# A change to a kernel

A Trainium2 kernel in raw Bass. Each change is traced through the code before it is run; then its result is given, and at the end why.

## The inputs

From the reference program:

~~~python
kernel_name = 'mk_lm_tower_d1_tok_ids2048_r4_6b1248'
_drawn_inputs = setup_inputs
def setup_inputs(seed: int=0):
    np.random.seed(seed)
    _w = jnp.asarray
    def _rec_inputs():
        import jax
        import jax.numpy as jnp
        _rk = jax.random.key(seed)
        x = jax.random.randint(jax.random.fold_in(_rk, 1), (4, 1024), 0, 168, jnp.int32)
        return x
    x = _rec_inputs()
    def _L0_tok_setup():
        import jax, jax.numpy as jnp
        import numpy as np
        NUM_SLOTS = 168
        NUM_CATS = 512
        BATCH, SEQ = (128, 200)
        key = jax.random.key(seed)
        k1, k2 = jax.random.split(key)
        inputs_hour = jax.random.randint(k1, (BATCH, SEQ), 0, NUM_SLOTS)
        catid_time_matrix = jax.random.normal(k2, (NUM_SLOTS, NUM_CATS), dtype=jnp.float32)
        return {'inputs_hour': inputs_hour, 'catid_time_matrix': catid_time_matrix}
    _L0_tok_all = _L0_tok_setup()
    _L0_tok_in = {k: v for k, v in _L0_tok_all.items() if k in ('catid_time_matrix',)}
    del _L0_tok_all
    def _L0_attn_setup():
        import jax, jax.numpy as jnp
        import numpy as np
        import math
        NUM_HEADS = 16
        key = jax.random.key(seed)
        ks = jax.random.split(key, 5)
        B, S, D = (2, 512, 512)
        scale = 1.0 / math.sqrt(D)
        return {'x': jax.random.normal(ks[0], (B, S, D), dtype=jnp.float32), 'Wq': jax.random.normal(ks[1], (D, D), dtype=jnp.float32) * scale, 'Wk': jax.random.normal(ks[2], (D, D), dtype=jnp.float32) * scale, 'Wv': jax.random.normal(ks[3], (D, D), dtype=jnp.float32) * scale, 'Wp': jax.random.normal(ks[4], (D, D), dtype=jnp.float32) * scale}
    _L0_attn_all = _L0_attn_setup()
    _L0_attn_in = {k: v for k, v in _L0_attn_all.items() if k in ('Wq', 'Wk', 'Wv', 'Wp')}
    del _L0_attn_all
    def _L0_ffn_setup():
        import jax, jax.numpy as jnp
        import numpy as np
        B, S, D_IN, D_OUT = (4, 512, 512, 512)
        EPS = 1e-10
        key = jax.random.key(seed)
        kx, kw, kb = jax.random.split(key, 3)
        x = jax.random.normal(kx, (B, S, D_IN), dtype=jnp.float32)
        weight = jax.random.normal(kw, (D_OUT, D_IN), dtype=jnp.float32) * 0.02
        bias = jax.random.normal(kb, (D_OUT,), dtype=jnp.float32) * 0.02
        return {'x': x, 'weight': weight, 'bias': bias}
    _L0_ffn_all = _L0_ffn_setup()
    _L0_ffn_in = {k: v for k, v in _L0_ffn_all.items() if k in ('weight', 'bias')}
    del _L0_ffn_all
    return {'x': x, 'L0_tok_catid_time_matrix': _L0_tok_in['catid_time_matrix'], 'L0_attn_Wq': _L0_attn_in['Wq'], 'L0_attn_Wk': _L0_attn_in['Wk'], 'L0_attn_Wv': _L0_attn_in['Wv'], 'L0_attn_Wp': _L0_attn_in['Wp'], 'L0_ffn_weight': _L0_ffn_in['weight'], 'L0_ffn_bias': _L0_ffn_in['bias']}
def setup_inputs(seed=0):
    import zlib
    import numpy as np
    out = dict(_drawn_inputs(seed))
    spreads = {}
    factors = {}
    for name, (base, spread) in spreads.items():
        noise = np.random.default_rng([zlib.crc32(name.encode()), seed]).standard_normal(out[name].shape)
        drawn = base * np.exp(spread * noise) if base else spread * noise
        out[name] = jnp.asarray(drawn.astype(out[name].dtype))
    for name, factor in factors.items():
        out[name] = (out[name] * factor).astype(out[name].dtype)
    return out
~~~

## The kernel

This version passes the check below. Parts that the changes do not touch are left out, as marked.

~~~python
from contextlib import ExitStack
import concourse.bass as bass
from concourse import mybir
ALU = mybir.AluOpType
ACT = mybir.ActivationFunctionType
AX = mybir.AxisListType
F32 = mybir.dt.float32
F16 = mybir.dt.float16
BF16 = mybir.dt.bfloat16
I32 = mybir.dt.int32
U32 = mybir.dt.uint32
ABSMAX = bass.bass_isa.ReduceOp.absmax
RADD = bass.bass_isa.ReduceOp.add
P = 128
LN_EPS = 1e-5
QUANT_EPS = 1e-10
NEG = -1e30
EXPONENT = 0x7F800000
X_SCALE = 1024.0
def lm_tower_kernel(nc, ids, table, wq_t, wk_t, wv_t, wp_t, wf_t, bias, out, probs_dram):
    B, S = ids.shape
    T, D = table.shape
    H = 16
    HD = D // H
    TB = T - P
    NT = B * S // P
    TPB = S // P
    PAIRS = NT // 2
    KC = D // P
    HG = 3
    NG = -(-H // HG)
    SLOTS = 2 * NG
    UH = 4
    GU = H // UH
# ... lines 35 to 37 left out
    LW, LT, LA = 1, 3, 4
    O_AT = (LA + NG - 1, LA + NG + 1)
    OT_AT = O_AT[1] + 1
    OL_AT = OT_AT + 1
    H_AT = {OL_AT + 1: range(0, 6), OL_AT + 2: range(6, 12)}
    N_AT = OL_AT + 3
    ST_AT = N_AT + 1
    XN_AT = ST_AT + 1
    XT_AT = XN_AT + 1
    XL_AT = XT_AT + 1
    Y_AT = {XL_AT + 1: range(0, 2), XL_AT + 2: range(2, 8)}
    B_AT = XL_AT + 1
    OUT_AT = XL_AT + 3
    BY_DVE = (5,)
    WP_AT, WF_AT = (0, 6), (0, 8)
    MASK_AT = ((1, 0), (1, 2), (2, 0))
    COUNTS_AHEAD = 12
    G_AT = (7, 10, 11, 11)
    PEELED = 3
    INV_SQRT = float(HD) ** -0.5
    ctx = ExitStack()
    with ctx:
        def sb(name, shape, dt):
            return ctx.enter_context(nc.sbuf_tensor(name, shape, dt))
        def sem(name):
            return ctx.enter_context(nc.semaphore(name))
        def pb(name):
            return ctx.enter_context(nc.psum_tensor(name, [P, 512], F32))
        tbl = sb("tbl", [P, 2, D], F32)
        wq = sb("wq", [P, KC, D], F32)
        wk = sb("wk", [P, KC, D], F32)
        wv = sb("wv", [P, KC, D], F32)
        wp = sb("wp", [P, KC, D], F32)
# ... lines 71 to 91 left out
        amax = sb("amax", [P, 4, 2], F32)
# ... lines 93 to 97 left out
        up = sb("up", [P, 4], F32)
# ... lines 99 to 103 left out
        khi = sb("khi", [P, KC, T], F16)
        klo = sb("klo", [P, KC, T], F16)
        kstack = sb("kstack", [P, H, T], F16)
        v_a = sb("v_a", [P, H, V1], F32)
        v_b = sb("v_b", [TB, H, V1], F32)
        v_rest = sb("v_rest", [HG * TB, NG, HG * V1], F32)
        wp_s = wq
        packed = ids_row[:].bitcast(F16).rearrange("p (w c n) -> p w c n", w=4, c=KC)
        wp_hi, wp_lo, wneg, wtern = (packed[:, i] for i in range(4))
        wabs = sb("wabs", [P, 1], F32)
        wsum = sb("wsum", [P, 1], F32)
        thr = sb("thr", [P, 4], F32)
        oh_row = sb("oh_row", [P, 2, B * S], F16)
# ... lines 117 to 121 left out
        NW, NWT = 3, 3
# ... lines 123 to 126 left out
        W = sb("W", [P, NW, HG, T], F32)
        WC = sb("WC", [P, NW, HG * T], F32)
        WT = sb("WT", [P, NWT, 4, P], F32)
# ... lines 130 to 133 left out
        o_hi, o_lo, x_hi, x_lo = (parts[:, i] for i in range(4))
# ... lines 135 to 144 left out
        sc = [pb("sc0"), pb("sc1")]
        ring = [pb("ring0"), pb("ring1")]
        av = [pb("av0"), pb("av1")]
        tl = [pb("tl0"), pb("tl1")]
        s_tbl, s_ids_row, s_ids_col, s_bias = sem("tbl_in"), sem("ids_row_in"), sem("ids_col_in"), sem("bias_in")
        s_wq, s_wk, s_wv, s_wp, s_wf = (sem(f"w{n}_in") for n in "qkvpf")
        s_const, s_zero, s_nmax, s_exp0, s_rsum = (sem(n) for n in ("const_set", "zero_set", "nmax_set", "exp0_done", "rsum_set"))
        s_probs, s_pdram, s_st0, s_var0, s_rstd0, s_lnt = (sem(n) for n in ("probs_set", "probs_stored", "st0_set", "var0_set", "rstd0_set", "lnt_set"))
        s_lntt_ps, s_lntt, s_q_ps, s_k_ps, s_v_ps = (sem(n) for n in ("lntT_psum", "lntT_set", "q_psum", "k_psum", "v_psum"))
        s_amax, s_gmax, s_kmax, s_up, s_downs, s_down = (sem(n) for n in ("amax_set", "gmax_set", "kmax_set", "up_set", "downs_set", "down_set"))
        s_qs, s_qhi, s_qlo = (sem(n) for n in ("qs_set", "qhi_set", "qlo_set"))
        s_ks, s_khi, s_klo, s_kst = (sem(n) for n in ("ks_set", "khi_set", "klo_set", "kstack_in"))
        s_va, s_vb, s_vrest = (sem(n) for n in ("va_set", "vb_set", "vrest_in"))
        s_wps, s_wphi, s_wplo = (sem(n) for n in ("wps_set", "wphi_set", "wplo_set"))
        s_wabs, s_wsum, s_thr, s_wneg, s_wtern = (sem(n) for n in ("wabs_set", "wsum_set", "thr_set", "wneg_set", "wtern_set"))
        s_ohrow, s_ohcol, s_ohsum, s_cnt_ps, s_cnt, s_mask = (sem(n) for n in ("ohrow_set", "ohcol_set", "ohsum_set", "count_psum", "count_set", "mask_set"))
        s_ring_in, s_ring_out = sem("ring_filled"), sem("ring_evacuated")
        s_score, s_nb, s_e = (sem(n) for n in ("scores_ready", "shift_ready", "exp_ready"))
        s_wpool, s_wdve = sem("weighted_by_pool"), sem("weighted_by_dve")
        s_q4 = [sem(f"q4_in{u}") for u in range(GU)]
        s_av, s_now, s_mnow = sem("attended"), sem("count_now_set"), sem("mask_now_set")
        s_rden, s_o, s_ot, s_ohi, s_olo = (sem(n) for n in ("rden_set", "o_ready", "oT_psum", "ohi_ready", "olo_ready"))
        s_h, s_h2, s_st, s_mv, s_vs, s_rstd, s_h2b = (sem(n) for n in ("h_psum", "h2_ready", "stats_ready", "meanvar_ready", "varscaled", "rstd_ready", "h2b_ready"))
        s_xn, s_xt, s_xhi, s_xlo, s_y, s_out = (sem(n) for n in ("xn_ready", "xT_psum", "xhi_ready", "xlo_ready", "y_psum", "out_ready"))
# ... lines 169 to 171 left out
        ids_flat = ids.rearrange("b s -> (b s)")
        def known(p):
            return p.__class__ is int
        def group_behind(p, j, lag):
            back = (j - lag) // SLOTS
            q, jj = p + back, (j - lag) % SLOTS
            if known(p) and not 0 <= q < PAIRS:
                return None
            return q, jj
        def tile_behind(p, j, at):
            if (j - at) % NG:
                return None
            d = (j - at) // NG
            q, s = p + d // 2, d % 2
            if known(p) and not 0 <= q < PAIRS:
                return None
            return q, s
        def gkey(p, j, more=0):
            return p * SLOTS + (j + more)
        def nkey(p, s, more=0):
            return p * 2 + (s + more)
        def wait(eng, s, value):
            if not known(value) or value > 0:
                eng.wait_ge(s, value)
        assert all(G_AT[u] > NG + (UH * u + UH - 1) // HG - 1 for u in range(GU))
        def units_after(j):
            return [u for u in range(GU) if G_AT[u] == j]
        def by_dve(jj):
            return jj % NG in BY_DVE
        DVE_SLOTS = [jj for jj in range(SLOTS) if by_dve(jj)]
        POOL_SLOTS = [jj for jj in range(SLOTS) if not by_dve(jj)]
        def wait_weighted(eng, q, jj):
            if by_dve(jj):
                eng.wait_ge(s_wdve, (q * len(DVE_SLOTS) + (DVE_SLOTS.index(jj) + 1)) * 2)
            else:
                eng.wait_ge(s_wpool, (q * len(POOL_SLOTS) + (POOL_SLOTS.index(jj) + 1)) * 2)
# ... lines 208 to 211 left out
        PER_PAIR = len(uses)
        def ring_index(p, kind, i):
            if known(p) and p < 0:
                return i
            at = uses.index((kind, i))
            if known(p) and p >= PAIRS - 1:
                lost = (GU if p == PAIRS else 0) + sum(k == "g" for k, _ in uses[:at]) * (p == PAIRS - 1)
                return GU - LT + PER_PAIR * p + at - lost
            return p * PER_PAIR + (GU - LT + at)
        def ring_bank(kind, i):
            return (GU - LT + uses.index((kind, i))) % 2
        def ring_of_group(p, j):
            return ring_index(p + (j + LT) // SLOTS, "t", (j + LT) % SLOTS)
        assert PER_PAIR % 2 == 0
        def bank_at(p, kind, i):
            if known(p):
                return ring[ring_index(p, kind, i) % 2]
            return ring[ring_bank(kind, i)]
        def weight(eng, ops, q, jj, c, done):
            n = len(heads[jj % NG])
            eng.wait_ge(s_e, gkey(q, jj, 1))
            if not known(q) or gkey(q, jj) >= NW:
                eng.wait_ge(s_ring_in, ring_of_group(q + (jj - NW) // SLOTS, (jj - NW) % SLOTS) + 1)
            w = W[:, jj % NW, 0:n, :]
            wide = WC[:, jj % NW, 0:n * P].rearrange("p (a t) -> p a t", a=n)
            rest = WC[:, jj % NW, n * P:n * T].rearrange("p (a t) -> p a t", a=n)
            ops.tensor_tensor(wide, w[:, :, 0:P], c[:, :, 0:P].to_broadcast([P, n, P]), ALU.mult).then_inc(done, 1)
            ops.tensor_tensor(rest, w[:, :, P:T], c[:, :, P:T].to_broadcast([P, n, TB]), ALU.mult).then_inc(done, 1)
        block = ctx.enter_context(nc.Block())
        @block.sync
        def _(sp):
            sp.dma_start(tbl[:, 0, :], table[0:P, :]).then_inc(s_tbl, 16)
            sp.dma_start(tbl[0:TB, 1, :], table[P:T, :]).then_inc(s_tbl, 16)
            sp.dma_start(ids_col[:], ids_flat.rearrange("(n p) -> p n", p=P), allow_slow_non_contiguous=True).then_inc(s_ids_col, 16)
            sp.dma_start(wk[:], wk_t.rearrange("(c p) n -> p c n", p=P)).then_inc(s_wk, 16)
            sp.dma_start(ids_row[:], ids_flat.rearrange("(a n) -> a n", a=1).to_broadcast([P, B * S])).then_inc(s_ids_row, 16)
            sp.dma_start(wq[:], wq_t.rearrange("(c p) n -> p c n", p=P)).then_inc(s_wq, 16)
            sp.dma_start(wv[:], wv_t.rearrange("(c p) n -> p c n", p=P)).then_inc(s_wv, 16)
            sp.wait_ge(s_probs, 2)
            sp.dma_start(probs_rows[0:P, :], probs[:, 0, :]).then_inc(s_pdram, 16)
            sp.dma_start(probs_rows[P:T, :], probs[0:TB, 1, :]).then_inc(s_pdram, 16)
            sp.dma_start(wp[:], wp_t.rearrange("(c p) n -> p c n", p=P)).then_inc(s_wp, 16)
            sp.dma_start(wf[:], wf_t.rearrange("(c p) n -> p c n", p=P)).then_inc(s_wf, 16)
            sp.dma_start(bias_b[:], bias.rearrange("(a d) -> a d", a=1).to_broadcast([P, D])).then_inc(s_bias, 16)
            sp.wait_ge(s_khi, 1)
            for r in (0, 1):
                for a in range(4):
                    sp.dma_start(kstack[HD * r:HD * r + HD, a::4, :], khi[HD * a:HD * a + HD, :, :]).then_inc(s_kst, 16)
            sp.wait_ge(s_klo, 1)
            for r in (2, 3):
                for a in range(4):
                    sp.dma_start(kstack[HD * r:HD * r + HD, a::4, :], klo[HD * a:HD * a + HD, :, :]).then_inc(s_kst, 16)
            sp.wait_ge(s_vb, 2)
            sp.wait_ge(s_zero, 2)
            for a in range(HG):
                n = len(range(a, H, HG))
                sp.dma_start(v_rest[TB * a:TB * a + TB, 0:n, V1 * a:V1 * a + V1], v_b[:, a::HG, :]).then_inc(s_vrest, 16)
            def spread(p, u):
                for odd in range(2):
                    for half in range(2):
                        sp.dma_start(q4[64 * half:64 * half + 64, UH * u + odd:UH * u + UH:2, :],
                                     qx[64 * odd:64 * odd + 64, u, :, :]).then_inc(s_q4[u], 16)
            for u in range(GU):
                sp.wait_ge(s_ring_out, u + 1)
                spread(0, u)
            def body(p):
                for j in range(SLOTS):
                    if not known(p) or p < PAIRS - 1:
                        for u in units_after(j):
                            sp.wait_ge(s_ring_out, ring_index(p, "g", u) + 1)
                            spread(p, u)
                    if (t := tile_behind(p, j, OUT_AT)) is not None:
                        q, s = t
                        sp.wait_ge(s_out, nkey(q, s, 1))
                        sp.dma_start(out_rows[bass.ds(q * (2 * P) + s * P, P), :], y[:, s, :]).then_inc(s_store[s], 16)
            for p in range(PEELED):
                body(p)
            with sp.Fori(PEELED, PAIRS - 1) as p:
                body(p)
            body(PAIRS - 1)
            body(PAIRS)
            body(PAIRS + 1)
            for s in range(2):
                sp.wait_ge(s_store[s], 16 * PAIRS)
        @block.gpsimd
        def _(pool):
# ... lines 298 to 304 left out
            nc.gpsimd.memset(neg_half[:], -0.5).then_inc(s_const, 1)
            pool.wait_ge(s_const, 6)
            nc.gpsimd.affine_select(out=ident[:], in_=ident[:], compare_op=ALU.not_equal, fill=1.0, base=0,
                                    pattern=[[-1, P]], channel_multiplier=1).then_inc(s_const, 1)
            nc.gpsimd.affine_select(out=ident16[:], in_=ident16[:], compare_op=ALU.not_equal, fill=1.0, base=0,
                                    pattern=[[-1, P]], channel_multiplier=1).then_inc(s_const, 1)
            nc.gpsimd.affine_select(out=tri[:], in_=tri[:], compare_op=ALU.is_ge, fill=0.0, base=0,
                                    pattern=[[1, P]], channel_multiplier=-1).then_inc(s_const, 1)
            nc.gpsimd.memset(ones16[:], 1.0).then_inc(s_const, 1)
            nc.gpsimd.memset(amax[:], 0.0).then_inc(s_zero, 1)
            nc.gpsimd.memset(v_rest[:], 0.0).then_inc(s_zero, 1)
            nc.gpsimd.memset(qstack[:, 1], 0.0).then_inc(s_zero, 1)
            pool.wait_ge(s_var0, 2)
            nc.gpsimd.tensor_tensor(rstd0[:, 0:1], var0[:, 0:1], neg_half[:, 0:1], ALU.pow).then_inc(s_rstd0, 1)
            nc.gpsimd.tensor_tensor(rstd0[0:TB, 1:2], var0[0:TB, 1:2], neg_half[0:TB, 0:1], ALU.pow).then_inc(s_rstd0, 1)
            pool.wait_ge(s_ids_col, 16)
            def fetch_ids(q, s):
                nc.gpsimd.tensor_copy(prow_id[:, s:s + 1], ids_col[:, bass.ds(q * 2 + s, 1)]).then_inc(s_pid, 1)
            def fetch(s):
                nc.gpsimd.indirect_dma_start(
                    prow[:, s, :], None, probs_rows[:, :],
                    bass.IndirectOffsetOnAxis(prow_id[:, s:s + 1].bitcast(U32), 0)).then_inc(s_prow[s], 16)
            for s in range(2):
                fetch_ids(0, s)
            pool.wait_ge(s_pdram, 32)
            pool.wait_ge(s_pid, 2)
            for s in range(2):
                fetch(s)
            for i, (w0, w1) in enumerate(((0, 2), (2, 4))):
                pool.wait_ge(s_amax, (4, 7)[i])
                nc.gpsimd.partition_all_reduce(gmax[:, w0:w1, :].rearrange("p a b -> p (a b)"),
                                               amax[:, w0:w1, :].rearrange("p a b -> p (a b)"), P, ABSMAX).then_inc(s_gmax, 1)
            pool.wait_ge(s_wabs, 1)
            nc.gpsimd.partition_all_reduce(wsum[:], wabs[:], P, RADD).then_inc(s_wsum, 1)
            pool.wait_ge(s_cnt, NT)
            pool.wait_ge(s_bias, 16)
            def body(p):
                for j in range(SLOTS):
                    if (t := group_behind(p, j, LW)) is not None and not by_dve(j - LW):
                        q, jj = t
                        if jj % NG == 0:
                            pool.wait_ge(s_now, nkey(q, jj // NG, 1))
                        weight(pool, nc.gpsimd, q, jj, count_now[:, jj // NG:jj // NG + 1, :], s_wpool)
                    if (t := tile_behind(p, j, ST_AT)) is not None:
                        q, s = t
                        pool.wait_ge(s_vs, nkey(q, s, 1))
                        wait(pool, s_xn, nkey(q, s, -1))
                        nc.gpsimd.tensor_tensor(rstd[:, s:s + 1], vs[:, s:s + 1], neg_half[:, 0:1],
                                                ALU.pow).then_inc(s_rstd, 1)
                    if (t := tile_behind(p, j, B_AT)) is not None:
                        q, s = t
                        more = not known(q) or q < PAIRS - 1
                        pool.wait_ge(s_h2, nkey(q, s, 1))
                        if more:
                            fetch_ids(q + 1, s)
                        wait(pool, s_out, nkey(q, s, -1))
                        if more:
                            pool.wait_ge(s_pid, nkey(q, s, 3))
                        nc.gpsimd.tensor_tensor(h2b[:, s, :], h2[:, s, :], bias_b[:], ALU.add).then_inc(s_h2b, 1)
                        if more:
                            fetch(s)
# ... lines 366 to 373 left out
        def _(act):
            for c, n in ((0, P), (1, TB)):
                act.wait_ge(s_nmax, c + 1)
                nc.scalar.activation(probs[0:n, c, :], tbl[0:n, c, :], ACT.Exp, bias=nmax[0:n, c:c + 1],
                                     accum_out=esum[0:n, c:c + 1]).then_inc(s_exp0, 1)
            for half in range(2):
                act.wait_ge(s_lntt_ps, half + 1)
                nc.scalar.copy(lnt_t[:, 2 * half:2 * half + 2, :],
                               tl[half][:, 0:2 * T].rearrange("p (c t) -> p c t", t=T)).then_inc(s_lntt, 1)
            def evacuate_counts(e):
                act.wait_ge(s_cnt_ps, e + 1)
                for b in range(2):
                    nc.scalar.copy(count[:, (2 * (e % 2) + b) * TPB + e // 2, :],
                                   tl[e % 2][:, b * T:b * T + T]).then_inc(s_cnt, 1)
            for e in range(COUNTS_AHEAD):
                evacuate_counts(e)
            act.wait_ge(s_zero, 3)
            for kc, n in ((0, P), (1, TB)):
                act.wait_ge(s_qs, kc + 1)
                src = qs[0:n, kc, :].rearrange("p (h d) -> p h d", h=H)
                nc.scalar.copy(qstack[0:n, kc, :, 0, :], src).then_inc(s_qhi, 1)
            act.wait_ge(s_ks, 2)
            nc.scalar.copy(khi[:], ks[:]).then_inc(s_khi, 1)
            for e in range(COUNTS_AHEAD, 2 * TPB):
                evacuate_counts(e)
            def evacuate_gather(u, bank):
                nc.scalar.copy(qx[:, u, :, :], bank[:].rearrange("p (v i) -> p v i", v=2)).then_inc(s_ring_out, 1)
            for u in range(GU):
                act.wait_ge(s_ring_in, u + 1)
                evacuate_gather(u, ring[u % 2])
            act.wait_ge(s_wf, 16)
            nc.scalar.activation(ids_row[:, 0:KC * D].bitcast(F32), wf[:].rearrange("p c n -> p (c n)"), ACT.Abs,
                                 accum_out=wabs[:]).then_inc(s_wabs, 1)
            def body(p):
                for j in range(SLOTS):
                    if (t := group_behind(p, j, LT)) is not None:
                        q, jj = t
                        act.wait_ge(s_ring_in, ring_index(p, "t", j) + 1)
                        wait(act, s_av, gkey(q, jj, 1 - NWT))
                        used = (HG + 1 if len(heads[jj % NG]) == HG else 2) * P
                        nc.scalar.copy(WT[:, jj % NWT, 0:used // P, :], bank_at(p, "t", j)[:, 0:used].rearrange(
                            "p (a i) -> p a i", i=P)).then_inc(s_ring_out, 1)
                    if not known(p) or p < PAIRS - 1:
                        for u in units_after(j):
                            act.wait_ge(s_ring_in, ring_index(p, "g", u) + 1)
                            act.wait_ge(s_q4[u], p * 64 + 64)
                            evacuate_gather(u, bank_at(p, "g", u))
                    if group_behind(p, j, 0) is not None:
                        n = len(heads[j % NG])
                        act.wait_ge(s_nb, gkey(p, j, 1))
                        if not known(p) or gkey(p, j) >= NW:
                            wait_weighted(act, p + (j - NW) // SLOTS, (j - NW) % SLOTS)
                        for a in range(n):
                            ex = nc.scalar.activation(W[:, j % NW, a, :], sc[j % 2][:, a * T:a * T + T], ACT.Exp,
                                                      bias=nb[:, j % 4, a:a + 1], scale=-1.0)
                        ex.then_inc(s_e, 1)
                    if known(p) and (p, j) == WP_AT:
                        act.wait_ge(s_wps, 1)
                        nc.scalar.copy(wp_hi, wp_s[:]).then_inc(s_wphi, 1)
                    if (t := tile_behind(p, j, OT_AT)) is not None:
                        q, s = t
                        act.wait_ge(s_ot, nkey(q, s, 1))
                        wait(act, s_h, nkey(q, s, -1))
                        nc.scalar.copy(o_hi[:, s], tl[s][:].rearrange("p (c i) -> p c i", c=KC)).then_inc(s_ohi, 1)
                    if (t := tile_behind(p, j, XT_AT)) is not None:
                        q, s = t
                        act.wait_ge(s_xt, nkey(q, s, 1))
                        wait(act, s_y, nkey(q, s, -1))
                        nc.scalar.copy(x_hi[:, s], tl[s][:].rearrange("p (c i) -> p c i", c=KC)).then_inc(s_xhi, 1)
            for p in range(PEELED):
                body(p)
            with act.Fori(PEELED, PAIRS - 1) as p:
                body(p)
            body(PAIRS - 1)
            body(PAIRS)
            body(PAIRS + 1)
        @block.vector
        def _(dve):
            dve.wait_ge(s_tbl, 32)
            for c, n in ((0, P), (1, TB)):
                nc.vector.tensor_reduce(nmax[0:n, c:c + 1], tbl[0:n, c, :], AX.X, ALU.max,
                                        negate=True).then_inc(s_nmax, 1)
            for c, n in ((0, P), (1, TB)):
                dve.wait_ge(s_exp0, c + 1)
                nc.vector.reciprocal(rsum[0:n, c:c + 1], esum[0:n, c:c + 1]).then_inc(s_rsum, 1)
                dve.wait_ge(s_rsum, c + 1)
                nc.vector.tensor_scalar(probs[0:n, c, :], probs[0:n, c, :], rsum[0:n, c:c + 1], None,
                                        ALU.mult).then_inc(s_probs, 1)
            for c, n in ((0, P), (1, TB)):
                dve.wait_ge(s_probs, c + 1)
# ... lines 464 to 470 left out
            def one_hot(b):
                nc.vector.tensor_tensor(
                    oh_col[:, b], ids_col[:, b * TPB:(b + 1) * TPB].unsqueeze(2).to_broadcast([P, TPB, T]),
                    id_free[:].unsqueeze(1).to_broadcast([P, TPB, T]), ALU.is_equal).then_inc(s_ohcol, 1)
            one_hot(0)
            for c, n in ((0, P), (1, TB)):
                dve.wait_ge(s_rstd0, c + 1)
                nc.vector.tensor_scalar(lnt[0:n, c, :], probs[0:n, c, :], mv0[0:n, c, 0:1], rstd0[0:n, c:c + 1],
                                        ALU.subtract, ALU.mult).then_inc(s_lnt, 1)
            for b in range(1, B):
                one_hot(b)
# ... lines 482 to 488 left out
            for c in range(2):
                nc.vector.tensor_scalar(oh_row[:, c, :], ids_row[:], id_part[:, c:c + 1], None,
                                        ALU.is_equal).then_inc(s_ohrow, 1)
            dve.wait_ge(s_zero, 1)
            for c in range(2):
                dve.wait_ge(s_k_ps, c + 1)
                nc.vector.tensor_reduce(amax[:, 1, c:c + 1], av[c][:, 0:2 * T], AX.X, ALU.max,
                                        apply_absolute_value=True).then_inc(s_amax, 1)
            for c, n in ((0, P), (1, TB)):
                dve.wait_ge(s_q_ps, c + 1)
                nc.vector.tensor_reduce(amax[0:n, 0, c:c + 1], sc[c][0:n, :], AX.X, ALU.max,
                                        apply_absolute_value=True).then_inc(s_amax, 1)
            def scale_up(i, w0, w1):
                dve.wait_ge(s_gmax, i + 1)
                nc.vector.tensor_reduce(kmax[:, w0:w1], gmax[:, w0:w1, :], AX.X, ALU.max).then_inc(s_kmax, 1)
                dve.wait_ge(s_kmax, 4 * i + 1)
                nc.vector.tensor_scalar(kmag[:, w0:w1], kmax[:, w0:w1], 1e-18, None, ALU.max).then_inc(s_kmax, 1)
                dve.wait_ge(s_kmax, 4 * i + 2)
                nc.vector.tensor_scalar(power[:, w0:w1].bitcast(U32), kmag[:, w0:w1].bitcast(U32), EXPONENT, None,
                                        ALU.bitwise_and).then_inc(s_kmax, 1)
                nc.vector.tensor_scalar(upinv[:, w0:w1].bitcast(U32), kmag[:, w0:w1].bitcast(U32), EXPONENT, EXPONENT,
                                        ALU.bitwise_and, ALU.bitwise_xor).then_inc(s_kmax, 1)
                dve.wait_ge(s_kmax, 4 * i + 4)
                nc.vector.tensor_scalar(up[:, w0:w1], upinv[:, w0:w1], 4096.0, None, ALU.mult).then_inc(s_up, 1)
            scale_up(0, 0, 2)
            nc.vector.tensor_tensor(downs[:, 0:1], power[:, 0:1], power[:, 1:2], ALU.mult).then_inc(s_downs, 1)
            dve.wait_ge(s_downs, 1)
            nc.vector.tensor_scalar(down[:, 0:1], downs[:, 0:1], -2.0 ** -26, INV_SQRT, ALU.mult, ALU.mult).then_inc(s_down, 1)
            dve.wait_ge(s_up, 1)
            for kc, n in ((0, P), (1, TB)):
                nc.vector.tensor_scalar(qs[0:n, kc, :], sc[kc][0:n, :], up[0:n, 0:1], None, ALU.mult).then_inc(s_qs, 1)
            for c in range(2):
                nc.vector.tensor_scalar(ks[:, 2 * c:2 * c + 2, :].rearrange("p c t -> p (c t)"), av[c][:, 0:2 * T],
                                        up[:, 1:2], None, ALU.mult).then_inc(s_ks, 1)
            for kc, n in ((0, P), (1, TB)):
                dve.wait_ge(s_qs, kc + 1)
                dve.wait_ge(s_qhi, kc + 1)
                nc.vector.tensor_tensor(qstack[0:n, kc, :, 1, :], qs[0:n, kc, :].rearrange("p (h d) -> p h d", h=H),
                                        qstack[0:n, kc, :, 0, :], ALU.subtract).then_inc(s_qlo, 1)
            dve.wait_ge(s_khi, 1)
            dve.wait_ge(s_ks, 2)
            nc.vector.tensor_tensor(klo[:], ks[:], khi[:], ALU.subtract).then_inc(s_klo, 1)
            dve.wait_ge(s_wp, 16)
            nc.vector.tensor_reduce(amax[:, 3, 0:1], wp[:].rearrange("p c n -> p (c n)"), AX.X, ALU.max,
                                    apply_absolute_value=True).then_inc(s_amax, 1)
            for c, n in ((0, P), (1, TB)):
                dve.wait_ge(s_v_ps, c + 1)
                nc.vector.tensor_reduce(amax[0:n, 2, c:c + 1], ring[c][0:n, :], AX.X, ALU.max,
                                        apply_absolute_value=True).then_inc(s_amax, 1)
            scale_up(1, 2, 4)
            dve.wait_ge(s_up, 2)
            nc.vector.tensor_scalar(v_b[:, :, 0:HD], ring[1][0:TB, :].rearrange("p (h d) -> p h d", h=H), up[0:TB, 2:3],
                                    None, ALU.mult).then_inc(s_vb, 1)
            nc.vector.memset(v_b[:, :, HD:V1], 1.0).then_inc(s_vb, 1)
            nc.vector.tensor_scalar(v_a[:, :, 0:HD], ring[0][:].rearrange("p (h d) -> p h d", h=H), up[:, 2:3],
                                    None, ALU.mult).then_inc(s_va, 1)
            nc.vector.memset(v_a[:, :, HD:V1], 1.0).then_inc(s_va, 1)
            dve.wait_ge(s_cnt, NT)
            def make_mask(b):
                h = slice(b * TPB, (b + 1) * TPB)
                nc.vector.tensor_scalar(mask[:, h, :], count[:, h, :], 0.0, NEG, ALU.is_equal, ALU.mult).then_inc(s_mask, 1)
            make_mask(0)
            def prepare_wp():
                nc.vector.tensor_tensor(downs[:, 1:2], power[:, 2:3], power[:, 3:4], ALU.mult).then_inc(s_downs, 1)
                dve.wait_ge(s_downs, 2)
                nc.vector.tensor_scalar(down[:, 1:2], downs[:, 1:2], 2.0 ** -26, None, ALU.mult).then_inc(s_down, 1)
                nc.vector.tensor_scalar(wp_s[:], wp[:], up[:, 3:4], None, ALU.mult).then_inc(s_wps, 1)
                dve.wait_ge(s_wphi, 1)
                dve.wait_ge(s_wps, 1)
                nc.vector.tensor_tensor(wp_lo, wp_s[:], wp_hi, ALU.subtract).then_inc(s_wplo, 1)
            def prepare_wf():
                dve.wait_ge(s_wsum, 1)
                nc.vector.tensor_scalar(thr[:, 0:1], wsum[:], 1.0 / (D * D), None, ALU.mult).then_inc(s_thr, 1)
                dve.wait_ge(s_thr, 1)
                nc.vector.tensor_scalar(thr[:, 1:2], thr[:, 0:1], QUANT_EPS, 0.5, ALU.add, ALU.mult).then_inc(s_thr, 1)
                nc.vector.tensor_scalar(thr[:, 3:4], thr[:, 0:1], 1.0 / X_SCALE, None, ALU.mult).then_inc(s_thr, 1)
                dve.wait_ge(s_thr, 3)
                nc.vector.tensor_scalar(thr[:, 2:3], thr[:, 1:2], -1.0, None, ALU.mult).then_inc(s_thr, 1)
                dve.wait_ge(s_thr, 4)
                nc.vector.tensor_scalar(wneg, wf[:], thr[:, 2:3], None, ALU.is_lt).then_inc(s_wneg, 1)
                dve.wait_ge(s_wneg, 1)
                nc.vector.scalar_tensor_tensor(out=wtern.rearrange("p c n -> p (c n)"),
                                               in0=wf[:].rearrange("p c n -> p (c n)"), scalar=thr[:, 1:2],
                                               in1=wneg.rearrange("p c n -> p (c n)"), op0=ALU.is_gt,
                                               op1=ALU.subtract).then_inc(s_wtern, 1)
            dve.wait_ge(s_down, 1)
            scores_out = dve.alloc_register("scores_out")
            def copy_mask(q, s):
                nc.vector.tensor_copy(mask_now[:, s % 2:s % 2 + 1, :],
                                      mask[:, bass.ds(q * 2 + s, 1), :]).then_inc(s_mnow, 1)
# ... lines 579 to 682 left out
        def _(pe):
# ... lines 684 to 693 left out
            def counts(n):
                for _ in range(n):
# ... lines 696 to 701 left out
                    if e == 0:
                        pe.wait_ge(s_lntt, 2)
                    wait(pe, s_cnt, 2 * (e - 1))
                    bank = tl[e % 2][:, 0:2 * T].rearrange("p (b t) -> p b t", b=2)
                    mm = nc.tensor.matmul(bank, tri[:], oh_col[:, 2 * b2:2 * b2 + 2, c, :], start=True, stop=(c == 0))
# ... lines 707 to 714 left out
                    mm = nc.tensor.matmul(av[g // 2][:, (g % 2) * T:(g % 2) * T + T], wk[:, c, g * P:g * P + P],
                                          lnt_t[:, c, :], start=(c == 0), stop=(c == KC - 1), skip_group_check=True)
                if g % 2:
                    mm.then_inc(s_k_ps, 1)
            for w, loaded, banks, made in ((wq, s_wq, sc, s_q_ps), (wv, s_wv, ring, s_v_ps)):
                pe.wait_ge(loaded, 16)
                for kc, (t0, n) in enumerate(((0, P), (P, TB))):
                    for c in range(KC):
                        mm = nc.tensor.matmul(banks[kc][0:n, :], lnt_t[:, c, t0:t0 + n], w[:, c, :],
                                              start=(c == 0), stop=(c == KC - 1))
                        if c == KC - 1:
                            mm.then_inc(made, 1)
                        counts(1)
            def gather(pair, u, bank):
                for v in range(UH // 2):
                    for kc in range(2):
                        rhs = oh_row[:, kc, bass.ds(pair * (2 * P), 2 * P)]
                        mm = nc.tensor.matmul(bank[:, v * 2 * P:(v + 1) * 2 * P],
                                              qstack[:, kc, UH * u + 2 * v:UH * u + 2 * v + 2, :, :].rearrange(
                                                  "p h r d -> p (h r d)"), rhs, start=(kc == 0), stop=(kc == 1))
                mm.then_inc(s_ring_in, 1)
            pe.wait_ge(s_ohrow, 2)
            pe.wait_ge(s_qlo, 2)
            pe.wait_ge(s_qhi, 2)
            pe.wait_ge(s_zero, 3)
            pe.wait_ge(s_va, 2)
            for u in range(GU):
                wait(pe, s_ring_out, u - 1)
                gather(0, u, ring[u % 2])
            pe.wait_ge(s_ks, 2)
            pe.wait_ge(s_kst, 16 * 16)
            pe.wait_ge(s_vrest, 16 * HG)
            def scores(p, j):
                s, g = j // NG, j % NG
                n = len(heads[g])
                for u in sorted({heads[g][0] // UH, heads[g][-1] // UH}):
                    pe.wait_ge(s_q4[u], p * 64 + 64)
                wait(pe, s_e, gkey(p, j, -1))
                for a, h in enumerate(heads[g]):
                    mm = nc.tensor.matmul(sc[j % 2][:, a * T:a * T + T], q4[:, h, s * P:s * P + P], kstack[:, h, :],
                                          start=True, stop=True, skip_group_check=True)
                mm.then_inc(s_score, 1)
            def transposes(p, j):
                q, jj = group_behind(p, j, LT)
                n = len(heads[jj % NG])
                e = ring_index(p, "t", j)
                pe.wait_ge(s_ring_out, e - 1)
                wait_weighted(pe, q, jj)
                bank, w = bank_at(p, "t", j), WC[:, jj % NW, :]
                for a in range(n):
                    nc.tensor.transpose(bank[:, a * P:a * P + P], w[:, a * P:a * P + P], ident[:])
                nc.tensor.transpose(bank[0:n * TB, n * P:n * P + P], w[:, n * P:n * T], ident[:]).then_inc(s_ring_in, 1)
            def attend(q, jj):
                s, g = jj // NG, jj % NG
                n = len(heads[g])
                pe.wait_ge(s_ring_out, ring_of_group(q, jj) + 1)
                b = 0 if heads[g][0] < HB0 else 1
                if heads[g][0] in (0, HB0):
                    wait(pe, s_o, nkey(q, s) * 2 + (b - 1))
                first = heads[g][0] in (0, HB0)
                for a, h in enumerate(heads[g]):
                    at = V1 * (h - HB0 * b)
                    nc.tensor.matmul(av[b][:, at:at + V1], WT[:, jj % NWT, a, :], v_a[:, h, :],
                                     start=(first and a == 0), stop=False, skip_group_check=True)
                at = V1 * (heads[g][0] - HB0 * b)
                nc.tensor.matmul(av[b][:, at:at + n * V1], WT[0:n * TB, jj % NWT, n, :], v_rest[0:n * TB, g, 0:n * V1],
                                 start=False, stop=(g in (NG // 2 - 1, NG - 1)), skip_group_check=True).then_inc(s_av, 1)
            def turn(src, s):
                for c in range(KC):
                    mm = nc.tensor.transpose(tl[s][:, c * P:c * P + P], src[:, s, c * P:c * P + P], ident[:])
                return mm
            wp_passes = [(c, a, b) for c in range(KC) for a, b in ((o_hi, wp_hi), (o_hi, wp_lo), (o_lo, wp_hi))]
            wf_passes = [(c, a, wtern) for a in (x_hi, x_lo) for c in range(KC)]
            def project(s, passes, which):
                for i in which:
                    c, a, b = passes[i]
                    mm = nc.tensor.matmul(tl[s][:], a[:, s, c, :], b[:, c, :], start=(i == 0), stop=(i == len(passes) - 1))
                return mm
            def body(p):
                for j in range(SLOTS):
                    if group_behind(p, j, 0) is not None:
                        scores(p, j)
                    if group_behind(p, j, LT) is not None:
                        transposes(p, j)
                    if (t := group_behind(p, j, LA)) is not None:
                        attend(*t)
                    if not known(p) or p < PAIRS - 1:
                        for u in units_after(j):
                            pe.wait_ge(s_ring_out, ring_index(p, "g", u) - 1)
                            gather(p + 1, u, bank_at(p, "g", u))
                    if (t := tile_behind(p, j, OT_AT)) is not None:
                        q, s = t
                        pe.wait_ge(s_o, nkey(q, s) * 2 + 2)
                        wait(pe, s_out, nkey(q, s, -1))
                        turn(o32, s).then_inc(s_ot, 1)
                    for at, which in H_AT.items():
                        if (t := tile_behind(p, j, at)) is not None:
                            q, s = t
                            if which[0] == 0:
                                pe.wait_ge(s_olo, nkey(q, s, 1))
                                if known(q) and q == 0:
                                    pe.wait_ge(s_wplo, 1)
                            mm = project(s, wp_passes, which)
                            if which[-1] == len(wp_passes) - 1:
                                mm.then_inc(s_h, 1)
                    if (t := tile_behind(p, j, XT_AT)) is not None:
                        q, s = t
                        pe.wait_ge(s_xn, nkey(q, s, 1))
                        turn(xn, s).then_inc(s_xt, 1)
                    for at, which in Y_AT.items():
                        if (t := tile_behind(p, j, at)) is not None:
                            q, s = t
                            if which[0] == 0:
                                pe.wait_ge(s_xlo, nkey(q, s, 1))
                                if known(q) and q == 0:
                                    pe.wait_ge(s_wtern, 1)
                            mm = project(s, wf_passes, which)
                            if which[-1] == len(wf_passes) - 1:
                                mm.then_inc(s_y, 1)
# ... lines 834 to 840 left out
def kernel(x, L0_tok_catid_time_matrix, L0_attn_Wq, L0_attn_Wk, L0_attn_Wv, L0_attn_Wp, L0_ffn_weight, L0_ffn_bias):
# ... lines 842 to 855 left out
    args = [nc.dram_tensor(n, a.shape, mybir.dt.from_np(a.dtype), kind="ExternalInput").ap() for n, a in arrays.items()]
    shape = (*arrays["ids"].shape, arrays["table"].shape[1])
    out = nc.dram_tensor("out", shape, F32, kind="ExternalOutput").ap()
    scratch = nc.dram_tensor("probs_by_id", arrays["table"].shape, F32, kind="Internal").ap()
# ... lines 860 to 863 left out
~~~

## The check

Each version is built for the chip and then run in the instruction-level simulator with its race detector on. The run must end, and the outputs must be finite and agree with the reference within bounds. A version can fail by a data race, a semaphore race, a deadlock, NaN or inf, wrong values, a read of memory that it has not written, or a refusal by the build. The simulator fills memory that was never written with NaN and refuses most reads of bytes that still belong to an earlier tile. The race detector takes semaphore waits and drains, with what follows from them, as order. Queue order serves between TensorE's matmuls and transposes, except in the row-tile case below; on another engine it does not order a compute instruction's write after an earlier compute instruction's read, whatever the distance. It also counts as data races, when nothing orders them, two engines on one PSUM bank and 32-partition quadrant, reads included; two matmuls from different row tiles of one tiling mode into one bank and quadrant; and two Pool instructions in which different Q7 cores both read or both write the same 16 partitions, the cores being counted from each operand's start partition. A wait on an engine's compute instruction covers its earlier compute instructions. Most reads of SBUF or PSUM bytes last written under another tensor's name are refused, padding included.

## Change 1, to the kernel above

~~~diff
--- before.py
+++ after.py
@@ -51,6 +51,7 @@
     BY_DVE = (5,)
     WP_AT, WF_AT = (0, 6), (0, 8)
     MASK_AT = ((1, 0), (1, 2), (2, 0))
+    KLO_BY_POOL = [(2, 2), (2, 3), (3, 0), (3, 1), (3, 2), (3, 3)]
     COUNTS_AHEAD = 12
     G_AT = (7, 10, 11, 11)
     PEELED = 3
@@ -107,7 +108,6 @@
         v_a = sb("v_a", [P, H, V1], F32)
         v_b = sb("v_b", [TB, H, V1], F32)
         v_rest = sb("v_rest", [HG * TB, NG, HG * V1], F32)
-        wp_s = wq
         packed = ids_row[:].bitcast(F16).rearrange("p (w c n) -> p w c n", w=4, c=KC)
         wp_hi, wp_lo, wneg, wtern = (packed[:, i] for i in range(4))
         wabs = sb("wabs", [P, 1], F32)
@@ -153,12 +153,12 @@
         s_lntt_ps, s_lntt, s_q_ps, s_k_ps, s_v_ps = (sem(n) for n in ("lntT_psum", "lntT_set", "q_psum", "k_psum", "v_psum"))
         s_amax, s_gmax, s_kmax, s_up, s_downs, s_down = (sem(n) for n in ("amax_set", "gmax_set", "kmax_set", "up_set", "downs_set", "down_set"))
         s_qs, s_qhi, s_qlo = (sem(n) for n in ("qs_set", "qhi_set", "qlo_set"))
-        s_ks, s_khi, s_klo, s_kst = (sem(n) for n in ("ks_set", "khi_set", "klo_set", "kstack_in"))
+        s_ks, s_khi, s_klo, s_kst, s_kst_pool = (sem(n) for n in ("ks_set", "khi_set", "klo_set", "kstack_in", "kstack_in_by_pool"))
         s_va, s_vb, s_vrest = (sem(n) for n in ("va_set", "vb_set", "vrest_in"))
-        s_wps, s_wphi, s_wplo = (sem(n) for n in ("wps_set", "wphi_set", "wplo_set"))
+        s_wphi, s_wplo = (sem(n) for n in ("wphi_set", "wplo_set"))
         s_wabs, s_wsum, s_thr, s_wneg, s_wtern = (sem(n) for n in ("wabs_set", "wsum_set", "thr_set", "wneg_set", "wtern_set"))
         s_ohrow, s_ohcol, s_ohsum, s_cnt_ps, s_cnt, s_mask = (sem(n) for n in ("ohrow_set", "ohcol_set", "ohsum_set", "count_psum", "count_set", "mask_set"))
-        s_ring_in, s_ring_out = sem("ring_filled"), sem("ring_evacuated")
+        s_ring_zero, s_ring_in, s_ring_out = sem("ring_zero"), sem("ring_filled"), sem("ring_evacuated")
         s_score, s_nb, s_e = (sem(n) for n in ("scores_ready", "shift_ready", "exp_ready"))
         s_wpool, s_wdve = sem("weighted_by_pool"), sem("weighted_by_dve")
         s_q4 = [sem(f"q4_in{u}") for u in range(GU)]
@@ -260,7 +260,8 @@
             sp.wait_ge(s_klo, 1)
             for r in (2, 3):
                 for a in range(4):
-                    sp.dma_start(kstack[HD * r:HD * r + HD, a::4, :], klo[HD * a:HD * a + HD, :, :]).then_inc(s_kst, 16)
+                    if (r, a) not in KLO_BY_POOL:
+                        sp.dma_start(kstack[HD * r:HD * r + HD, a::4, :], klo[HD * a:HD * a + HD, :, :]).then_inc(s_kst, 16)
             sp.wait_ge(s_vb, 2)
             sp.wait_ge(s_zero, 2)
             for a in range(HG):
@@ -330,10 +331,17 @@
             pool.wait_ge(s_pid, 2)
             for s in range(2):
                 fetch(s)
-            for i, (w0, w1) in enumerate(((0, 2), (2, 4))):
-                pool.wait_ge(s_amax, (4, 7)[i])
+            def reduce_amax(w0, w1):
                 nc.gpsimd.partition_all_reduce(gmax[:, w0:w1, :].rearrange("p a b -> p (a b)"),
                                                amax[:, w0:w1, :].rearrange("p a b -> p (a b)"), P, ABSMAX).then_inc(s_gmax, 1)
+            pool.wait_ge(s_amax, 5)
+            reduce_amax(0, 2)
+            pool.wait_ge(s_klo, 1)
+            for i, (r, a) in enumerate(KLO_BY_POOL):
+                if i == len(KLO_BY_POOL) // 2:
+                    pool.wait_ge(s_amax, 7)
+                    reduce_amax(2, 4)
+                nc.gpsimd.dma_start(kstack[HD * r:HD * r + HD, a::4, :], klo[HD * a:HD * a + HD, :, :]).then_inc(s_kst_pool, 16)
             pool.wait_ge(s_wabs, 1)
             nc.gpsimd.partition_all_reduce(wsum[:], wabs[:], P, RADD).then_inc(s_wsum, 1)
             pool.wait_ge(s_cnt, NT)
@@ -400,10 +408,14 @@
                 nc.scalar.copy(qx[:, u, :, :], bank[:].rearrange("p (v i) -> p v i", v=2)).then_inc(s_ring_out, 1)
             for u in range(GU):
                 act.wait_ge(s_ring_in, u + 1)
-                evacuate_gather(u, ring[u % 2])
+                evacuate_gather(u, sc[u % 2])
             act.wait_ge(s_wf, 16)
+            act.wait_ge(s_ohrow, 2)
             nc.scalar.activation(ids_row[:, 0:KC * D].bitcast(F32), wf[:].rearrange("p c n -> p (c n)"), ACT.Abs,
                                  accum_out=wabs[:]).then_inc(s_wabs, 1)
+            act.wait_ge(s_up, 2)
+            act.wait_ge(s_wabs, 1)
+            nc.scalar.activation(wp_hi, wp[:], ACT.Copy, scale=up[:, 3:4]).then_inc(s_wphi, 1)
             def body(p):
                 for j in range(SLOTS):
                     if (t := group_behind(p, j, LT)) is not None:
@@ -427,19 +439,6 @@
                             ex = nc.scalar.activation(W[:, j % NW, a, :], sc[j % 2][:, a * T:a * T + T], ACT.Exp,
                                                       bias=nb[:, j % 4, a:a + 1], scale=-1.0)
                         ex.then_inc(s_e, 1)
-                    if known(p) and (p, j) == WP_AT:
-                        act.wait_ge(s_wps, 1)
-                        nc.scalar.copy(wp_hi, wp_s[:]).then_inc(s_wphi, 1)
-                    if (t := tile_behind(p, j, OT_AT)) is not None:
-                        q, s = t
-                        act.wait_ge(s_ot, nkey(q, s, 1))
-                        wait(act, s_h, nkey(q, s, -1))
-                        nc.scalar.copy(o_hi[:, s], tl[s][:].rearrange("p (c i) -> p c i", c=KC)).then_inc(s_ohi, 1)
-                    if (t := tile_behind(p, j, XT_AT)) is not None:
-                        q, s = t
-                        act.wait_ge(s_xt, nkey(q, s, 1))
-                        wait(act, s_y, nkey(q, s, -1))
-                        nc.scalar.copy(x_hi[:, s], tl[s][:].rearrange("p (c i) -> p c i", c=KC)).then_inc(s_xhi, 1)
             for p in range(PEELED):
                 body(p)
             with act.Fori(PEELED, PAIRS - 1) as p:
@@ -449,6 +448,7 @@
             body(PAIRS + 1)
         @block.vector
         def _(dve):
+            nc.vector.memset(ring[1][:], 0.0).then_inc(s_ring_zero, 1)
             dve.wait_ge(s_tbl, 32)
             for c, n in ((0, P), (1, TB)):
                 nc.vector.tensor_reduce(nmax[0:n, c:c + 1], tbl[0:n, c, :], AX.X, ALU.max,
@@ -494,6 +494,9 @@
                 dve.wait_ge(s_k_ps, c + 1)
                 nc.vector.tensor_reduce(amax[:, 1, c:c + 1], av[c][:, 0:2 * T], AX.X, ALU.max,
                                         apply_absolute_value=True).then_inc(s_amax, 1)
+            dve.wait_ge(s_wp, 16)
+            nc.vector.tensor_reduce(amax[:, 3, 0:1], wp[:].rearrange("p c n -> p (c n)"), AX.X, ALU.max,
+                                    apply_absolute_value=True).then_inc(s_amax, 1)
             for c, n in ((0, P), (1, TB)):
                 dve.wait_ge(s_q_ps, c + 1)
                 nc.vector.tensor_reduce(amax[0:n, 0, c:c + 1], sc[c][0:n, :], AX.X, ALU.max,
@@ -528,9 +531,6 @@
             dve.wait_ge(s_khi, 1)
             dve.wait_ge(s_ks, 2)
             nc.vector.tensor_tensor(klo[:], ks[:], khi[:], ALU.subtract).then_inc(s_klo, 1)
-            dve.wait_ge(s_wp, 16)
-            nc.vector.tensor_reduce(amax[:, 3, 0:1], wp[:].rearrange("p c n -> p (c n)"), AX.X, ALU.max,
-                                    apply_absolute_value=True).then_inc(s_amax, 1)
             for c, n in ((0, P), (1, TB)):
                 dve.wait_ge(s_v_ps, c + 1)
                 nc.vector.tensor_reduce(amax[0:n, 2, c:c + 1], ring[c][0:n, :], AX.X, ALU.max,
@@ -552,10 +552,11 @@
                 nc.vector.tensor_tensor(downs[:, 1:2], power[:, 2:3], power[:, 3:4], ALU.mult).then_inc(s_downs, 1)
                 dve.wait_ge(s_downs, 2)
                 nc.vector.tensor_scalar(down[:, 1:2], downs[:, 1:2], 2.0 ** -26, None, ALU.mult).then_inc(s_down, 1)
-                nc.vector.tensor_scalar(wp_s[:], wp[:], up[:, 3:4], None, ALU.mult).then_inc(s_wps, 1)
                 dve.wait_ge(s_wphi, 1)
-                dve.wait_ge(s_wps, 1)
-                nc.vector.tensor_tensor(wp_lo, wp_s[:], wp_hi, ALU.subtract).then_inc(s_wplo, 1)
+                nc.vector.scalar_tensor_tensor(out=wp_lo.rearrange("p c n -> p (c n)"),
+                                               in0=wp[:].rearrange("p c n -> p (c n)"), scalar=up[:, 3:4],
+                                               in1=wp_hi.rearrange("p c n -> p (c n)"), op0=ALU.mult,
+                                               op1=ALU.subtract).then_inc(s_wplo, 1)
             def prepare_wf():
                 dve.wait_ge(s_wsum, 1)
                 nc.vector.tensor_scalar(thr[:, 0:1], wsum[:], 1.0 / (D * D), None, ALU.mult).then_inc(s_thr, 1)
@@ -718,6 +719,7 @@
                     mm.then_inc(s_k_ps, 1)
             for w, loaded, banks, made in ((wq, s_wq, sc, s_q_ps), (wv, s_wv, ring, s_v_ps)):
                 pe.wait_ge(loaded, 16)
+                pe.wait_ge(s_ring_zero, 1)
                 for kc, (t0, n) in enumerate(((0, P), (P, TB))):
                     for c in range(KC):
                         mm = nc.tensor.matmul(banks[kc][0:n, :], lnt_t[:, c, t0:t0 + n], w[:, c, :],
@@ -737,13 +739,13 @@
             pe.wait_ge(s_qlo, 2)
             pe.wait_ge(s_qhi, 2)
             pe.wait_ge(s_zero, 3)
-            pe.wait_ge(s_va, 2)
             for u in range(GU):
                 wait(pe, s_ring_out, u - 1)
-                gather(0, u, ring[u % 2])
+                gather(0, u, sc[u % 2])
+            pe.wait_ge(s_ring_out, GU)
             pe.wait_ge(s_ks, 2)
-            pe.wait_ge(s_kst, 16 * 16)
-            pe.wait_ge(s_vrest, 16 * HG)
+            pe.wait_ge(s_kst, 16 * (16 - len(KLO_BY_POOL)))
+            pe.wait_ge(s_kst_pool, 16 * len(KLO_BY_POOL))
             def scores(p, j):
                 s, g = j // NG, j % NG
                 n = len(heads[g])
@@ -759,6 +761,8 @@
                 n = len(heads[jj % NG])
                 e = ring_index(p, "t", j)
                 pe.wait_ge(s_ring_out, e - 1)
+                if known(p) and gkey(q, jj) == 0:
+                    pe.wait_ge(s_va, 2)
                 wait_weighted(pe, q, jj)
                 bank, w = bank_at(p, "t", j), WC[:, jj % NW, :]
                 for a in range(n):
@@ -769,6 +773,9 @@
                 n = len(heads[g])
                 pe.wait_ge(s_ring_out, ring_of_group(q, jj) + 1)
                 b = 0 if heads[g][0] < HB0 else 1
+                if known(q) and gkey(q, jj) == 0:
+                    pe.wait_ge(s_va, 2)
+                    pe.wait_ge(s_vrest, 16 * HG)
                 if heads[g][0] in (0, HB0):
                     wait(pe, s_o, nkey(q, s) * 2 + (b - 1))
                 first = heads[g][0] in (0, HB0)
~~~

### Trace

1. The hunks, in order.
 - KLO_BY_POOL: six (r, a) pairs.
 - `wp_s = wq` goes.
 - Semaphores: s_kst_pool and s_ring_zero added, s_wps removed.
 - SP skips six klo DMAs.
 - Pool: first amax reduce waits s_amax 5; six klo DMAs to kstack on s_kst_pool, the second reduce between them at s_amax 7.
 - ACT start: gathers read from sc[0], sc[1]; s_ohrow wait before the Abs; wp_hi written from wp with scale up[:, 3:4].
 - ACT body: three blocks removed (wp_hi copy, o_hi copy with s_ohi, x_hi copy with s_xhi).
 - DVE: memset of ring[1]; wp absmax moved before the q absmax; wp_lo fused.
 - PE: s_ring_zero wait, startup gathers into sc, s_va and s_vrest waits moved to the first transposes and attend.

2. KLO_BY_POOL and s_kst. Rows r in (2, 3) give eight DMAs; six go to Pool, so SP issues 8 + 2 = 10. PE waits s_kst at 16*(16-6) = 160 and s_kst_pool at 96. The DMAs are fp16 to fp16, and each names its own partitions and heads. The Trainium skill says only the full count means the data landed; both waits are full counts. Pool reads klo after `pool.wait_ge(s_klo, 1)`. Closed.

3. Is the s_amax count right? DVE order is now: k c=0 (1), k c=1 (2), wp (3), q c=0 (4), q c=1 (5), v (6, 7). Pool's 5 covers both q and both k entries; 7 covers v and wp. The writes of amax follow `dve.wait_ge(s_zero, 1)`. Closed.

4. Can the Pool order form a cycle? Pool waits s_klo, which needs s_khi from ACT and s_ks from DVE. s_ks needs up from scale_up(0), hence gmax 1, already issued. ACT reaches khi after twelve count evacuations and s_qhi, neither needing the second reduce. DVE issues klo before the v reductions that raise s_amax to 7. The early `dve.wait_ge(s_wp, 16)` needs SP past `sp.wait_ge(s_probs, 2)`, which DVE raised far earlier. No cycle here.

5. wp_hi and the Abs share ids_row. packed is 4*4*512 fp16 = 16 KiB per partition; wp_hi and wp_lo are its first 8 KiB, exactly the Abs output of 2048 fp32. ACT waits s_wabs 1 before wp_hi, and s_ohrow 2 closes the one-hot reads of ids_row. wp_lo is written after `dve.wait_ge(s_wphi, 1)`, which covers the earlier Abs. wp itself: s_up 2 follows Pool's reduce of amax, whose wp entry DVE made after s_wp. up[:, 3:4] is a per-partition fp32 scale in SBUF. Closed.

6. Startup gathers in sc. DVE's last reads of sc are the qs instructions; PE waits s_qlo 2, and each qlo waits its qs. u = 0, 1 fill sc[0], sc[1]; u = 2 waits s_ring_out 1, u = 3 waits 2. Before the scores, `pe.wait_ge(s_ring_out, GU)` requires all four evacuations. No bank race.

7. ring banks with the gathers gone. The first transposes come at p=0, j=3, q=0, jj=0, so gkey is 0 and s_va 2 is waited; DVE reads ring[1] for v_b before ring[0] for v_a, so both reads are covered. Does ACT's copy of 512 columns read unwritten rows? The rest block writes 3*40 = 120 rows, leaving 120 to 127. In ring[0] the V matmul wrote all 128 partitions. In ring[1] it wrote 40, but the memset wrote the whole bank under that same name, and PE waits s_ring_zero before V. Closed. v_a and v_rest are waited in the first attend.

8. wp_lo's fused operation: in0 fp32 wp, scalar up, in1 fp16 wp_hi, all in SBUF from partition 0. DVE waited s_up 2 earlier. Legal and ordered.

9. The removed ACT blocks. The wp_hi copy has its replacement in step 5. The other two were:
 `nc.scalar.copy(o_hi[:, s], tl[s][:]...).then_inc(s_ohi, 1)` and `nc.scalar.copy(x_hi[:, s], ...).then_inc(s_xhi, 1)`.
 Is either re-added? No plus line in any hunk names o_hi, x_hi, s_ohi or s_xhi. The omitted DVE body (579 to 682) is unchanged: the hunk at old 552 ends with an offset of +1 and the next, at 718 to 719, keeps it, with no hunk between. So no engine has taken over the copies.

10. Who depends on them? PE's project waits `pe.wait_ge(s_olo, nkey(q, s, 1))`, then reads o_hi and o_lo. No PE line waits s_ohi. In the passing version the ACT write of o_hi must be ordered before PE's read, and o_lo is the remainder after o_hi; the chain therefore goes through the omitted DVE code that waits s_ohi before making o_lo and raising s_olo. Those exact DVE lines are left out; the printed PE waits and the old ACT increments fix that dependency.

11. First trips by hand. H=16, HG=3 give NG=6, SLOTS=12; LA=4 gives O_AT=(9, 11), OT_AT=12, OL_AT=13. For tile q=0, s=0: p=1, j=0 gives d=(0-12)/6=-2, so q=0, s=0. PE transposes o32 into tl[0] and raises s_ot to 1. ACT no longer does anything at this slot, so s_ohi stays 0. At p=1, j=1 DVE's o_lo work needs s_ohi 1. At OL_AT+1=14, that is p=1, j=2, PE waits s_olo 1. With DVE stopped, s_olo stays 0 and PE stops.
 SP then waits for s_out, which also never rises. ACT and Pool exhaust their slots and stop behind missing scores and shifts. A middle pair in the loop and the last pair are never reached.

12. Alternative: if DVE had no such wait, it would make o_lo from an o_hi that ACT no longer writes, which would likely be a never-written read. That would contradict the ordering required of the passing version, so it ranks lower.

13. Weighing: the startup moves close. The loss of both increments is certain on every schedule and is met in the second pair. The forecast is a hang: DVE waiting for s_ohi at 1, PE for s_olo, SP for s_out. The unwritten read is the second possibility.

Verdict before the run: it deadlocks (chance of passing: 3 in 100).

### Result

The version deadlocked.

~~~text
DeadlockException: Deadlock detected!
simulate(): machine quiescent with 17 timeline(s) still parked — deadlock:
  core 0 I-123: parked on SemWait { wait: SyncWait { sync_type: semaphore, id: 157, ant_name: Some("ring_evacuated"), wait_mode: sem_ge_imm, wait_value: Some(26), wait_reg: None }, receive_overhead_ns: 0 }
  core 0 I-1615: parked on SemWait { wait: SyncWait { sync_type: semaphore, id: 173, ant_name: Some("ohi_ready"), wait_mode: sem_ge_imm, wait_value: Some(1), wait_reg: None }, receive_overhead_ns: 7 }
  core 0 I-2669: parked on SemWait { wait: SyncWait { sync_type: semaphore, id: 174, ant_name: Some("olo_ready"), wait_mode: sem_ge_imm, wait_value: Some(1), wait_reg: None }, receive_overhead_ns: 12 }
  core 0 I-345: parked on SemWait { wait: SyncWait { sync_type: semaphore, id: 160, ant_name: Some("exp_ready"), wait_mode: sem_ge_imm, wait_value: Some(15), wait_reg: None }, receive_overhead_ns: 8 }
[cut]
~~~

## Trying a fix

Steps 9 to 11 found this fault. The message's waits for "ohi_ready" at 1 and "olo_ready" at 1 are step 11's two stops; its list is cut. A repair must give back both s_ohi and s_xhi with their copies, on ACT, where the working kernel had them.

~~~diff
--- before.py
+++ after.py
@@ -440,4 +440,14 @@
                                                       bias=nb[:, j % 4, a:a + 1], scale=-1.0)
                         ex.then_inc(s_e, 1)
+                    if (t := tile_behind(p, j, OT_AT)) is not None:
+                        q, s = t
+                        act.wait_ge(s_ot, nkey(q, s, 1))
+                        wait(act, s_h, nkey(q, s, -1))
+                        nc.scalar.copy(o_hi[:, s], tl[s][:].rearrange("p (c i) -> p c i", c=KC)).then_inc(s_ohi, 1)
+                    if (t := tile_behind(p, j, XT_AT)) is not None:
+                        q, s = t
+                        act.wait_ge(s_xt, nkey(q, s, 1))
+                        wait(act, s_y, nkey(q, s, -1))
+                        nc.scalar.copy(x_hi[:, s], tl[s][:].rearrange("p (c i) -> p c i", c=KC)).then_inc(s_xhi, 1)
             for p in range(PEELED):
                 body(p)
~~~

Each tile again raises s_ohi and s_xhi once, after its transpose and after the matmuls that last read the same half. The wp_hi copy stays at the start. The hang may have hidden a fault: the removed s_wps wait also ordered DVE's write of down[:, 1:2]. PE's s_wplo wait before the first projection, then s_h, should carry that order to a later DVE use, though the reading lines are left out. Chance of passing: 88 in 100.

The patched version passed the check.

The pass confirms the cause and shows that no other fault that the check finds hid behind the hang; the patched version was not run on a chip. The patch cures: it keeps the startup moves and gives up only the removal of the two copies from ACT's loop. "must give back ... on ACT" is too strong: VectorE can read PSUM too, though its loop is left out. The run does not show which wait orders `down[:, 1:2]`.

## Why change 1 failed

A wait needs an increment that some engine still issues: the rule follows from the code and the message. Before the change, the ACT body met it with one increment of s_ohi and one of s_xhi per tile. A chip would hang too: the Trainium skill's page on debugging hangs lists an unsatisfiable set of semaphore waits as a cause of hangs (not run).

The trace in hindsight. The forecast of a hang was right, and by the true cause: step 9 decided it.

Step 11 is false in "SP then waits for s_out", and step 13 repeats it. OUT_AT is 23, so the first s_out wait stands at p=1, j=11; SP stops earlier, at ring_evacuated 26, which fits p=1, j=7: 1 + 16 + 8 + 1, with 16 uses per pair, though the list `uses` itself is left out. Step 11's "missing scores" is also false: at p=1, j=2 PE calls `scores(p, j)` before its s_olo wait, so the scores of key 14 were issued; the shift is likely what ACT lacks. Nor do ACT and Pool "exhaust their slots": the wait for exp_ready at 15 fits Pool at p=1, j=3, with most pairs still ahead. Step 11's "ACT no longer does anything at this slot" is too broad: at p=1, j=0 ACT still copies a bank of transposes into WT and runs its Exp, and only the o_hi copy is gone.

Steps 10 and 11 inferred the DVE wait from left-out lines; the message shows a wait for ohi_ready at 1, likely DVE's. The printed part of the message shows no wait for s_xhi, and the lines that wait for it are left out. Step 12's never-written read is settled: the wait exists, and the patched version writes o_hi.

To carry over. When a change removes instructions, list every `then_inc` in the removed lines and check, for each, that the lines that are left still raise that semaphore as far as the remaining waits count, on whichever engine they stand.
